# A change to a kernel

A Trainium2 kernel in raw Bass. Each change is traced through the code before it is run; then its result is given, and at the end why.

## The inputs

From the reference program:

~~~python
kernel_name = 'mk_adaln_attn_ffn_d1_seqx_r4_7770c5'
~~~

The reference program's inputs, by name, type and shape:

~~~text
x: float32 [2, 1024, 256]
fside_Bx2_0: float32 [2, 2]
condB_angle: float32 [2]
condB_zX: float32 [2]
condB_zY: float32 [2]
condB_zR: float32 [2]
L0_attn_WQ: float32 [256, 256]
L0_attn_bQ: float32 [256]
L0_attn_WK: float32 [256, 256]
L0_attn_bK: float32 [256]
L0_attn_WV: float32 [256, 256]
L0_attn_bV: float32 [256]
L0_attn_WO: float32 [16, 256]
L0_attn_bO: float32 [256]
L0_ffn_W_router: float32 [256, 8]
L0_ffn_b_router: float32 [8]
L0_ffn_W1: float32 [8, 256, 1024]
L0_ffn_b1: float32 [8, 1024]
L0_ffn_W2: float32 [8, 1024, 256]
L0_ffn_b2: float32 [8, 256]
~~~

## The kernel

This version passes the check below. Parts that the changes do not touch are left out, as marked.

~~~python
from contextlib import ExitStack
import concourse.bass as bass
import numpy as np
from concourse import mybir
ALU = mybir.AluOpType
ACT = mybir.ActivationFunctionType
AX_X = mybir.AxisListType.X
F32 = mybir.dt.float32
BF16 = mybir.dt.bfloat16
I32 = mybir.dt.int32
P = 128
NB, S, D = 2, 1024, 256
H, DH = 16, 16
E, FF = 8, 1024
SB = S // P
NBLK = NB * SB
DC = D // P
FC = FF // P
SHEAR = 192
J = D + 2 * SHEAR
JB = J // P
R = 6
# ... lines 23 to 29 left out
PAD_X = 76
PADW = PAD_X + D
# ... lines 32 to 36 left out
KX = (D - 1) / S
KY = (S - 1) / D
SLOT_TILES = 2 * NB * S // P + E - 1
REGION = NB * S
HG = 4
# ... lines 42 to 51 stand in the diff
OUT_BANK = 3
SIDE_BANK = 4
EARLY_PAIRS = {8: [(0, 7), (1, 7)], 9: [(0, 0), (1, 0)], 10: [(0, 1), (1, 1)], 11: [(0, 5), (1, 5)]}
LATE_PAIRS = {0: [(0, 4), (1, 4)], 1: [(0, 2), (1, 2)], 2: [(0, 6), (1, 6)], 3: [(0, 9), (1, 9)],
# ... lines 56 to 66 stand in the diff
PART_STORES = 16 * 3
N_WEIGHTS = 3 + 2 + 1 + 2 + 1 + 5
QK_CHUNKS = 2 * DC * S // 512
PART_SLOTS = 4
PROJ_BATCH = QK_CHUNKS + SB // 2
PROJECTION_WORDS = NB * S // P * H * (DH + 1) + 2 * 512 + PART_SLOTS * 3 * 256
ARENA = 37636
# ... lines 74 to 85 left out
def constants():
    p = np.arange(P)
    eye = np.eye(P)
    second = np.eye(P, k=1) + np.eye(P, k=-1) - 2 * eye
    first, last = second.copy(), second.copy()
    first[1, 0] = 2
# ... lines 92 to 94 left out
    part = {
# ... lines 96 to 111 left out
class Steps:
    def __init__(self, eng, sem, base=0, hold=None):
        self.eng, self.sem, self.base, self.n = eng, sem, base, 0
        self.hold = hold or eng.wait_ge
    def mark(self, ins):
        ins.then_inc(self.sem, 1)
        self.n += 1
    def wait(self):
        self.hold(self.sem, self.base + self.n)
    def do(self, ins):
        self.mark(ins)
        self.wait()
def build(nc, x, shift, angle, zx, zy, zr, wq, bq, wk, bk, wv, bv, wo, bo, wr, br, w1, b1, w2, b2, consts, out):
    ctx = ExitStack()
    with ctx:
        def sb(name, shape, dt=F32):
            return ctx.enter_context(nc.sbuf_tensor(name, shape, dt))
        def sem(name):
            return ctx.enter_context(nc.semaphore(name))
        def dram(name, shape, dt=F32):
            return nc.dram_tensor(name, shape, dt, kind="Internal").ap()
        padded = dram("padded", [NB * PADH * PADW + PAD_END])
        table = [dram(f"table{b}", [XW * R * J]) for b in range(NB)]
        fracs = dram("fracs", [NB * J * 2])
# ... lines 136 to 141 left out
        def const(name):
            at, width = CONST_AT[name]
            return cst[:, at:at + width]
        ident = const("identity")
# ... lines 146 to 153 left out
        row_bias = sb("row_bias", [P, NBLK, 4])
# ... lines 155 to 190 left out
        arena = sb("arena", [P, ARENA])
        def region(first=0):
            at = [first]
            def tile(shape, dt=F32):
                n = int(np.prod(shape))
                words = n if dt != BF16 else (n + 1) // 2
                flat = arena[:, at[0]:at[0] + words]
                at[0] += words
                assert at[0] <= ARENA, at[0]
                if dt != F32:
                    flat = flat.bitcast(dt)
                names = [f"a{i}" for i in range(len(shape))]
                if len(shape) == 1:
                    return flat
                return flat.rearrange(f"p ({' '.join(names)}) -> p {' '.join(names)}",
                                      **{n_: k for n_, k in zip(names, shape)})
            return tile
# ... lines 208 to 237 left out
        z_t = region(LATE_AT)([S])
        max_parts = region(ARENA - PROJECTION_WORDS - 2 * HG * SB)([2, HG * SB])
        late_at = ARENA - PROJECTION_WORDS + SB * H * (DH + 1)
        x1_words = x1[:].rearrange("p i d -> p (i d)")
# ... lines 242 to 263 stand in the diff
        x_tile = tile([ROW])
        x_t = tile([DC, P])
# ... lines 266 to 273 left out
        psum = ctx.enter_context(nc.psum_tensor("psum", [P, 8, 512], F32))
        banks = [psum[:, i] for i in range(8)]
# ... lines 276 to 296 left out
        warp_dve = sem("warp_dve")
        warp_mixed = sem("warp_mixed")
# ... lines 299 to 306 stand in the diff
        warp_turned = sem("warp_turned")
        xwT_done = sem("xwT_done")
        weights_in = sem("weights_in")
        masks_set = sem("masks_set")
# ... lines 311 to 315 left out
        parts_stored = [sem(f"parts_stored{u}") for u in range(PART_SLOTS)]
        stack_in = [sem(f"stack_in{g}") for g in range(NG)]
# ... lines 318 to 321 left out
        pv_done = sem("pv_done")
        max_scored = sem("max_scored")
        max_read = sem("max_read")
# ... lines 325 to 365 left out
        def warp_stages(eng):
# ... lines 367 to 372 left out
            yield strip_stage(0, JB - 1, JB - 1)
            yield "rows", 1
            yield strip_stage(1, 0, JB)
            with eng.Fori(0, SB // 4) as it:
                for i in range(2):
                    n = JB + 1 + i
# ... lines 379 to 386 stand in the diff
        ROUTE_PLAN = [("turn_du", LAP_ORDER[LAP_ORDER.index(i) + 2]) if what == "turn_du_next" else (what, i)
# ... lines 388 to 405 stand in the diff
            for j, (n, s) in enumerate(PROJECT_AT):
# ... lines 407 to 416 stand in the diff
                if n:
                    at[2].insert(0, ("sum", 0, n - 1))
                if n == NG:
                    for i, s in ((1, 3), (0, 4)):
                        at[s].append(("turn_z", i, 0))
# ... lines 422 to 435 left out
        ATTENTION = attention_plan()
# ... lines 437 to 441 left out
        USE_OF = {}
        for n_, at_ in enumerate(ATTENTION):
# ... lines 444 to 457 left out
        def chunk_of(r):
            qb, kc = (r, 0) if r < 4 else (4 + (r - 4) // 2, (r - 4) % 2)
            return qb, kc, min((qb + 1) * P - kc * 512, 512)
        @block.sync
        def _(sp):
# ... lines 463 to 475 left out
            def parts_are_stored(b, c):
                for u in range(PART_SLOTS):
                    sp.wait_ge(parts_stored[u], PART_STORES * (2 * b + c + 1))
            def load_stack(n, g):
                for kind in range(2):
                    sp.dma_start(stacks[0:KROWS, g, kind],
                                 qk_rows[kind, n * HG:(n + 1) * HG].rearrange("h d i s -> (d i) h s")
                                 ).then_inc(stack_in[g], 16)
# ... lines 484 to 503 left out
            for stage, b, *at in warp_stages(sp):
                if stage == "strip":
# ... lines 506 to 508 left out
                    for k, (x0, w) in enumerate(XBLOCKS):
                        sp.dma_start(table_v[b][x0:x0 + w, :, bass.ds(q * P, P)],
                                     strip[u][0:w, k]).then_inc(strip_stored[u], 16)
                elif stage == "project":
                    store_parts(b, range(PART_SLOTS))
# ... lines 514 to 526 stand in the diff
                    sp.dma_start(stacks[KROWS + i:KROWS + i + 1, bass.ds(g, 1), 0].rearrange("p g h s -> p (g h s)"),
                                 neg_parts[0:HG * SB, i]).then_inc(neg_in, 16)
            def clear_pairs(part):
                rows = E * REGION // NG
                sp.dma_start(pairs_x[bass.ds(part * rows, rows), :].rearrange("(p i two) d -> p i (two d)", p=P, two=2),
                             zeros[:, 0:2 * ROW].unsqueeze(1).broadcast_to([P, rows // P // 2, 2 * ROW])
                             ).then_inc(pairs_cleared, 16)
            def load_w1(e):
                sp.dma_start(w1_all[:, bass.ds(e, 1)].squeeze(1),
# ... lines 536 to 550 stand in the diff
            clear_pairs(0)
            parts_are_stored(1, 1)
            sp.wait_ge(pv_done, (NG - 1) * NS)
            load_stack(2 * NG - 2, NG - 2)
            store_neg(NG, 0)
            clear_pairs(1)
            sp.wait_ge(pv_done, NG * NS)
# ... lines 558 to 587 left out
            for t in range(SLOT_TILES):
# ... lines 589 to 591 left out
                sp.dma_start(x_tile, pairs_x[bass.ds(row, P), :]).then_inc(x_in, 16)
            sp.wait_ge(y_stored, 16 * SLOT_TILES)
            sp.dma_start(out.rearrange("b s d -> (b s) d"), results[P:P + NB * S]).then_inc(all_out, 16)
            sp.wait_ge(all_out, 16)
# ... lines 596 to 603 stand in the diff
            block_base = it * (2 * SLOW_BLOCK) + u * SLOW_BLOCK
# ... lines 605 to 611 stand in the diff
            steps.do(g.tensor_copy(slow_par[:, 4:8], row(row_bias)))
            steps.do(g.tensor_scalar(us, const("column"), par[0], par[2], ALU.mult, ALU.add))
            steps.do(g.tensor_scalar(us, us, -2.0, float(D + 2), ALU.max, ALU.min))
            steps.do(g.tensor_scalar(vs, const("column"), par[1], par[3], ALU.mult, ALU.add))
            steps.do(g.tensor_scalar(vs, vs, -2.0, float(S + 2), ALU.max, ALU.min))
            steps.do(g.memset(ix, float(b * PADH * PADW)))
            for ax, w, pad, width in ((0, us, PAD_X, 1), (1, vs, PAD_Y, PADW)):
                steps.do(g.tensor_copy(slow_i, w))
                steps.do(g.tensor_copy(fl, slow_i))
                steps.do(g.tensor_tensor(ab, fl, w, ALU.subtract))
                steps.do(g.tensor_scalar(ab, ab, 0.0, None, ALU.is_gt))
                steps.do(g.tensor_tensor(fl, fl, ab, ALU.subtract))
                steps.do(g.tensor_tensor(w, w, fl, ALU.subtract))
                steps.do(g.tensor_scalar(w, w, par[4 + 2 * ax + 1], None, ALU.subtract))
                steps.do(g.tensor_scalar(slow_frac[:, :, ax], w, -1.0, None, ALU.add))
                steps.do(g.tensor_scalar(fl, fl, float(pad), None, ALU.add))
                steps.do(g.tensor_scalar(fl, fl, float(width), None, ALU.mult))
                steps.do(g.tensor_tensor(ix, ix, fl, ALU.add))
            steps.do(g.tensor_copy(slow_i, ix))
            steps.do(g.memset(slow_run[:, 0:2], 0.0))
            assert steps.n == SLOW_HEAD, steps.n
            with pool.Fori(0, D) as j:
                inner = Steps(pool, slow_steps[b], block_base + SLOW_HEAD + j * SLOW_POINT, pool_hold)
                inner.do(g.tensor_copy(slow_col, slow_i[:, bass.ds(j, 1)]))
                g.indirect_dma_start(slow_run, None, padded.unsqueeze(0),
                                     bass.IndirectOffsetOnAxis(ap=slow_col, axis=1)).then_inc(slow_landed[b][u], 16)
                pool_hold(slow_landed[b][u], it * (16 * D) + j * 16 + 16)
                for r in range(2):
# ... lines 640 to 645 stand in the diff
            lap = lap_x[:, 2 * i:2 * i + 2]
            eng.tensor_tensor(lap[:, :, 1:D - 1], y[:, :, 0:D - 2], y[:, :, 2:D], ALU.add).then_inc(done, 1)
            eng.tensor_scalar(lap[:, :, 0:1], y[:, :, 1:2], 2.0, None, ALU.mult).then_inc(done, 1)
            eng.tensor_scalar(lap[:, :, D - 1:D], y[:, :, D - 2:D - 1], 2.0, None, ALU.mult).then_inc(done, 1)
        @block.gpsimd
        def _(pool):
# ... lines 652 to 657 left out
            for stage, b, *at in warp_stages(pool):
# ... lines 659 to 669 left out
                elif stage == "taps":
                    pair, = at
                    it = pair - b * SB // 2
# ... lines 673 to 678 left out
                    with pool.If(beyond < 1):
                        steps = Steps(pool, fast_steps[b], it * 4, pool_hold)
                        for u in range(2):
                            blk = pair * 2 + u
# ... lines 683 to 689 left out
                            for d in range(3):
                                for r, words in RUNS:
                                    at_ = (d * 3 + r) * J
# ... lines 693 to 696 left out
                    with pool.If(beyond > 0):
                        for u in range(2):
                            def land(slow_frac):
                                cuts = [i * D // (LANDED // 16) for i in range(LANDED // 16 + 1)]
                                for first, end in zip(cuts, cuts[1:]):
                                    pool.dma_start(frac[u][:, first:end],
                                                   slow_frac[:, first:end]).then_inc(taps_landed[u], 16)
# ... lines 704 to 706 left out
            g_ = nc.gpsimd
            def group_of_v(n):
                b, g = n // NG, n % NG
                if g == 0:
                    pool.wait_ge(v_ready, b + 1)
                    pool.wait_ge(stacks_set, 1)
                if n >= 2:
                    pool.wait_ge(pv_done, (n - 1) * NS)
# ... lines 715 to 773 stand in the diff
            pool.wait_ge(index_ready, NB + 1)
            steep_1 = pool.value_load(steep[0:1, SB:SB + 1], min_val=0, max_val=1)
            with pool.If(steep_1 < 1):
# ... lines 777 to 785 stand in the diff
                pool.wait_ge(halved, QK_CHUNKS + j + 1)
                g_.tensor_tensor(parts[j % PART_SLOTS][:, 2], resid[j % 2], parts[j % PART_SLOTS][:, 1],
                                 ALU.subtract).then_inc(parts_ready, 1)
            def sideways(b):
                for k, i in enumerate(ROW_ORDER):
# ... lines 791 to 819 left out
        def _(act):
# ... lines 821 to 829 left out
            act.dma_start(bv_rows[:], bv.unsqueeze(0).broadcast_to([P, D])).then_inc(weights_in, 16)
            for i, z in enumerate((zx, zy, zr)):
                act.dma_start(z_cols[:, i], z.unsqueeze(0).broadcast_to([P, NB])).then_inc(weights_in, 16)
            act.dma_start(wr_cols[:], wr.rearrange("(c p) e -> p c e", p=P)).then_inc(weights_in, 16)
            act.dma_start(br_row[:], br.unsqueeze(0).broadcast_to([P, E])).then_inc(weights_in, 16)
            act.dma_start(b1_rows[:], b1.rearrange("e (f p) -> (e f) p", p=P)).then_inc(weights_in, 16)
# ... lines 836 to 861 stand in the diff
                    act.wait_ge(strip_stored[u], turn * 48 + 48)
                    for g in range(3):
# ... lines 864 to 869 left out
                elif stage == "taps":
                    pair, = at
                    steps = Steps(act, act_hats, pair * 4)
                    for u in range(2):
                        blk = pair * 2 + u
                        act.wait_ge(taps_landed[u], pair * LANDED + LANDED)
                        act.wait_ge(warp_mixed, blk + 1)
                        for ax in range(2):
                            f = frac[u][:, :, ax]
                            up = row_bias[:, bass.ds(blk, 1), 2 * ax]
                            down = row_bias[:, bass.ds(blk, 1), 2 * ax + 1]
# ... lines 881 to 885 left out
                        for ax in range(2):
                            h = hats[u][:, ax]
                            ins = nc.scalar.activation(h[:, 1], h[:, 3], ACT.Relu, bias=const("ones")[:, 0:1],
                                                       scale=-1.0)
                        ins.then_inc(hats_ready, 1)
                    for u in range(2):
                        blk = pair * 2 + u
                        act.wait_ge(warp_turned, blk + 1)
                        nc.scalar.activation(xwT[:, :, bass.ds(blk * P, P)],
                                             banks[6 + u][:, 0:D].rearrange("p (c q) -> p c q", c=DC),
                                             ACT.Copy).then_inc(xwT_done, 1)
                elif stage == "project":
                    act.wait_ge(weights_in, 16 * N_WEIGHTS)
                    for j in range(QK_CHUNKS):
                        (kind, c, half), n = chunk_place(j), b * QK_CHUNKS + j
                        act.wait_ge(projected, b * PROJ_BATCH + j + 1)
                        if n >= PART_SLOTS:
# ... lines 903 to 911 stand in the diff
            for u in range(2):
                act.wait_ge(strip_stored[u], 48 * (JB + 1))
            for g in range(NG):
# ... lines 915 to 923 stand in the diff
                act.wait_ge(parts_stored[j % PART_SLOTS], PART_STORES * (2 + j // PART_SLOTS))
                nc.scalar.activation(parts[j % PART_SLOTS][:, 0], banks[side_banks(USE_OF["project", j, 1])],
                                     ACT.Identity, bias=bqk[:, kind, c:c + 1]).then_inc(first_parts, 1)
            def exponential(n, s, h):
# ... lines 928 to 931 left out
                if at >= 2:
                    act.wait_ge(pv_done, at - 1)
                act.wait_ge(scored, turn + 1)
                nc.scalar.activation(probs[at % 2][h][:, q0:512], banks[turn % SCORE_BANKS][:, q0:512],
                                     ACT.Exp, scale=DH ** -0.5).then_inc(exp_done, 1)
# ... lines 937 to 942 left out
            def scale(b, k):
# ... lines 944 to 946 left out
                nc.scalar.activation(du[:, rows], x1[:, rows], ACT.Identity,
                                     bias=z_cols[:, 4, b:b + 1], scale=z_cols[:, 3, b:b + 1]).then_inc(scaled, 1)
# ... lines 949 to 988 left out
        def _(pe):
            pe.wait_ge(consts_in, 16)
            t_ = nc.tensor
            def chunk(bank, g, h, r):
                qb, kc, keys = chunk_of(r)
                head = bass.ds(h, 1)
                diagonal = qb // 4 == kc
                ins = t_.matmul(bank[:, 0:keys],
                                stacks[0:KROWS, bass.ds(g, 1), 0, head, qb * P:(qb + 1) * P].squeeze(1).squeeze(1),
                                stacks[0:KROWS, bass.ds(g, 1), 1, head, kc * 512:kc * 512 + keys].squeeze(1).squeeze(1),
                                start=True, stop=not diagonal)
                if diagonal:
                    at_ = qb * P - kc * 512
                    ins = t_.matmul(bank[:, at_:at_ + P], ident_b[:], mask_qk[:], start=False, stop=True)
                return ins
# ... lines 1004 to 1017 left out
            for stage, b, *at in warp_stages(pe):
                if stage == "strip":
                    q, n, u, turn = at
                    pe.wait_ge(band_landed[u], turn * 16 + 16)
                    for g in range(6):
# ... lines 1023 to 1028 left out
                        for r in range(3):
                            at_ = (3 * half + r) * PADW + x0
                            ins = t_.transpose(banks[g][0:w, r * P:(r + 1) * P], band[u][:, at_:at_ + w], ident)
                        ins.then_inc(strips_turned, 1)
                elif stage == "taps":
                    for u in range(2):
                        blk = at[0] * 2 + u
                        pe.wait_ge(warp_mixed, blk + 3)
                        pe.wait_ge(xwT_done, blk + 1)
                        for c in range(DC):
# ... lines 1039 to 1051 stand in the diff
                    pe.wait_ge(strip_act, 3 * 2 * JB + 3)
                    pe.wait_ge(strip_dve, 3 * 2 * JB + 3)
                    for j in range(QK_CHUNKS):
                        project_qk(banks[j], b, j).then_inc(projected, 1)
                    for j in range(SB // 2):
                        pe.wait_ge(proj_read, b * QK_CHUNKS + j + 1)
                        project_v(banks[j], b, j).then_inc(projected, 1)
                    pe.wait_ge(proj_read, (b + 1) * QK_CHUNKS)
# ... lines 1060 to 1065 stand in the diff
                b = m
                bank = banks[side_banks(use)]
                pe.wait_ge(max_read, uses_read_before(use) + 2)
                def read(what_, i_):
                    pe.wait_ge(max_read, USE_OF[what_, i_, b] + 1 + 2)
# ... lines 1071 to 1077 stand in the diff
                elif what == "values":
                    ins = project_v(bank, m, i)
                elif what == "pair":
                    if m not in stacks_read:
                        pe.wait_ge(stack_in[m % NG], STACK_IN * (m // NG + 1))
                        stacks_read.append(m)
                    pair, r = i
# ... lines 1085 to 1097 left out
                elif what == "attend":
                    pe.wait_ge(z_turned, 2 * b + (1 if i >= 2 else 2))
                    for k in range(2):
                        at_ = (2 * i + k) * P
# ... lines 1102 to 1234 left out
        def _(dve):
# ... lines 1236 to 1379 left out
            dve.sem_inc(xwT_done, 2)
# ... lines 1381 to 1388 left out
            def second_part(b, j):
                dve.wait_ge(proj_read, b * QK_CHUNKS + j + 1)
                v.tensor_copy(parts[j % PART_SLOTS][:, 1], resid[j % 2]).then_inc(halved, 1)
            def third_part(b, j):
# ... lines 1393 to 1401 stand in the diff
                                       bv_rows[:].rearrange("p (h d) -> p h d", h=H).unsqueeze(1)
                                       .broadcast_to([P, 2, H, DH]), ALU.add)
            steps.do(v.memset(max_parts, -3.0e38))
            for stage, b, *at in warp_stages(dve):
                if stage == "strip":
                    q, n, u, turn = at
                    dve.wait_ge(strip_stored[u], turn * 48 + 48)
                    for g in range(3, 6):
# ... lines 1410 to 1412 left out
                        v.tensor_copy(strip[u][0:w, k, 3 * half:3 * half + 3],
                                      banks[g][0:w, 0:3 * P].rearrange("p (r q) -> p r q", r=3)).then_inc(strip_dve, 1)
                elif stage == "rows":
                    rows_of(b)
                elif stage == "taps":
                    pair, = at
                    st = Steps(dve, warp_dve, pair * 10)
                    for u in range(2):
                        blk = pair * 2 + u
                        dve.wait_ge(taps_landed[u], pair * LANDED + LANDED)
                        dve.wait_ge(hats_ready, blk + 1)
                        hat = hats[u][:, 0, 0:3].unsqueeze(2).broadcast_to([P, 3, 3, D])
                        st.do(v.tensor_tensor(taps[u], taps[u], hat, ALU.mult))
                        for d in (1, 2):
                            st.do(v.tensor_tensor(taps[u][:, 0], taps[u][:, 0], taps[u][:, d], ALU.add))
                        st.do(v.tensor_tensor(taps[u][:, 0], taps[u][:, 0], hats[u][:, 1, 0:3], ALU.mult))
# ... lines 1429 to 1439 stand in the diff
                            second_part(b, j - 1)
                        if j < QK_CHUNKS:
# ... lines 1442 to 1449 left out
                    for j in range(SB // 2):
                        dve.wait_ge(projected, b * PROJ_BATCH + QK_CHUNKS + j + 1)
                        steps.mark(values_out(banks[j], b, j))
# ... lines 1453 to 1459 stand in the diff
                Steps(dve, max_steps, n * 4).do(v.tensor_tensor(neg_max, max_parts[:, 0], max_parts[:, 1], ALU.max))
                v.tensor_scalar(neg_max, neg_max, -1.0, None, ALU.mult).then_inc(neg_ready, 1)
            def side(what, i, m):
                use = USE_OF[what, i, m]
# ... lines 1464 to 1468 left out
                dve.wait_ge(max_scored, use + 1)
                if what == "turn_w":
                    blk = b * SB + i
                    v.tensor_copy(xwT[:, :, blk * P:(blk + 1) * P],
                                  bank[:, 0:D].rearrange("p (c q) -> p c q", c=DC)).then_inc(max_read, 1)
                elif what == "project":
# ... lines 1475 to 1478 left out
                    v.scalar_tensor_tensor(out=resid[i % 2], in0=bank, scalar=bqk[:, kind, c:c + 1],
                                           in1=parts[i % PART_SLOTS][:, 0], op0=ALU.add,
                                           op1=ALU.subtract).then_inc(max_read, 1)
                elif what == "values":
                    dve.wait_ge(v_cleared, 2)
                    values_out(bank, b, i).then_inc(max_read, 1)
                    if i == SB // 2 - 1:
                        dve.wait_ge(max_read, use + 3)
                        dve.sem_inc(v_ready, 1)
# ... lines 1488 to 1498 stand in the diff
                    st = Steps(dve, max_steps, n * 4 + 1)
                    nr, parts_ = neg_rows[0:HG * SB], neg_parts[0:HG * SB]
                    v.tensor_copy(nr, bank[0:HG * SB, 0:P]).then_inc(max_read, 1)
                    dve.wait_ge(max_read, use + 3)
# ... lines 1503 to 1508 left out
                elif what == "sum":
                    turn = 2 * n + 1 - i
                    st = Steps(dve, norm_steps, turn * 2)
# ... lines 1512 to 1610 left out
            def homes():
                for b in range(NB):
                    for k in range(2):
                        ts(du_rows[:, b * SB:(b + 1) * SB, (ROW - 1) * (1 - k)], const("row"),
# ... lines 1615 to 1622 stand in the diff
                side(*use)
            ts(ex[:, 0], ex[:, 0], float(P - 1), ALU.add, 1.0 / P, ALU.mult)
# ... lines 1625 to 1678 left out
def kernel(**inputs):
# ... lines 1680 to 1683 left out
    for name in _INS:
        a = np.ascontiguousarray(inputs[name])
        arrays[name] = a
        args.append(nc.dram_tensor(name, a.shape, mybir.dt.from_np(a.dtype), kind="ExternalInput").ap())
    arrays["constants"] = constants()
    args.append(nc.dram_tensor("constants", arrays["constants"].shape, F32, kind="ExternalInput").ap())
    args.append(nc.dram_tensor("result", (NB, S, D), F32, kind="ExternalOutput").ap())
# ... lines 1691 to 1693 left out
~~~

## The check

Each version is built for the chip and then run in the instruction-level simulator with its race detector on. The run must end, and the outputs must be finite and agree with the reference within bounds. A version can fail by a data race, a semaphore race, a deadlock, NaN or inf, wrong values, a read of memory that it has not written, or a refusal by the build. The simulator fills memory that was never written with NaN and refuses most reads of bytes that still belong to an earlier tile.

## Change 1, to the kernel above

~~~diff
--- before.py
+++ after.py
@@ -42,10 +42,13 @@
 NG = H // HG
 PRODUCTS = [(0, 0), (0, 1), (0, 2), (1, 0), (1, 1), (2, 0)]
 KROWS = DH * len(PRODUCTS)
-CHUNKS = HG * 12
+CHUNKS = HG * 12 // 2
 STEPS = [(1, 0), (1, 7), (1, 1), (1, 6), (1, 2), (1, 5), (1, 3), (1, 4), (0, 0), (0, 3), (0, 1), (0, 2)]
 NS = len(STEPS)
 LATE_AT = 27648
+PROBS_AT = NG * 2 * HG * S // 2
+V_GROUP_AT = PROBS_AT + 2 * HG * 512
+O_GROUP_AT = V_GROUP_AT + 2 * SB * HG * 32 + HG * SB + P + 3 * P // 2
 MIX_AT, MIX_HATS = 24984, 24984 + 2 * 3 * 2 * 256
 HALF_ENDS = {7: 1, 11: 0}
 SCORE_BANKS = 3
@@ -56,11 +59,11 @@
               4: [(0, 8), (1, 8)], 5: [(0, 3), (1, 3)], 6: [(0, 10), (1, 10)], 7: [(0, 11), (1, 11)]}
 LAST_PAIR = (1, 11)
 ALL_PAIRS = [(pair, r) for r in (0, 7, 1, 5, 4, 2, 6, 9, 8, 3, 10, 11) for pair in range(2)]
-HATS_AT = {3: (0, 2), 4: (0, 6), 5: (0, 10), 6: (1, 2), 7: (1, 8)}
-TURN_AT = [(0, 1), (0, 2), (0, 4), (0, 9), (1, 2), (1, 8), (2, 2), (2, 8)]
-PROJECT_AT = [(2, 8), (2, 9), (2, 10), (2, 11), (3, 0), (3, 0), (3, 1), (3, 1)]
-VALUES_AT = [(3, 2), (3, 2), (3, 3), (3, 3)]
-FIRST_OF_NEXT = (3, 3)
+HATS_AT = {4: (0, 5), 5: (0, 10), 6: (1, 3), 7: (1, 8)}
+FINISH_AT = {2: (0, 2), 3: (0, 7), 4: (1, 0), 5: (1, 5), 6: (1, 10), 7: (2, 3)}
+TURN_AT = [(0, 0), (0, 1), (0, 3), (0, 8), (1, 1), (1, 6), (1, 11), (2, 4)]
+PROJECT_AT = [(2, 4), (2, 5), (2, 6), (2, 7), (2, 8), (2, 9), (2, 10), (2, 11)]
+VALUES_AT = [(3, 0), (3, 0), (3, 1), (3, 1)]
 TURN_STEP = 8
 STACK_IN = 16 * 2
 PART_RUNS = [[(0, 0, 1, 3), (3, 1, 1, 2), (5, 2, 1, 1)], [(0, 0, 3, 1), (3, 0, 2, 1), (5, 0, 1, 1)]]
@@ -242,22 +245,28 @@
         def column(words, at):
             return words[:, at:at + 3 * J].rearrange("p (r j) -> p r j", r=3)[:, :, 0:D]
         late_places = [[(x1_words, 0), (x1_words, 2 * J + D), (arena, MIX_AT)],
-                       [(arena, MIX_AT + 2 * J + D), (arena, late_at), (arena, late_at + 2 * J + D)]]
+                       [(arena, MIX_AT + 2 * J + D), (arena, late_at), (arena, late_at + 2 * J + D)],
+                       [(arena, MIX_AT + 2 * J + D), (arena, PROBS_AT), (arena, PROBS_AT + 2 * J + D)]]
         late_taps = [[column(*place) for place in places] for places in late_places]
         late_words = [[words[:, at:at + 2 * J + D] for words, at in places] for places in late_places]
         late_x1 = x1_words[:, 2 * (2 * J + D):]
         tile = region(late_at + 2 * (2 * J + D))
         late_hats = [[late_x1[:, 0:3 * D].rearrange("p (k d) -> p k d", k=3), region(MIX_HATS)([3, D])],
-                     [tile([3, D]), tile([3, D])]]
-        late_frac = [sb("late_frac", [P, D, 2]), tile([D, 2])]
-        late_warped = [late_x1[:, 3 * D:4 * D], tile([D])]
+                     [tile([3, D]), tile([3, D])],
+                     [region(PROBS_AT + 2 * (2 * J + D))([3, D]), region(O_GROUP_AT)([3, D])]]
+        row_end = sb("row_end", [P, 1])[:]
+        late_frac = [sb("late_frac", [P, D, 2])[:], tile([D, 2]), region(V_GROUP_AT)([D, 2])]
+        late_warped = [late_x1[:, 3 * D:4 * D], tile([D]), region(MIX_HATS + 3 * D)([D])]
         late_slow = []
-        for u in range(2):
-            five, rest = late_words[1 - u][0], late_words[1 - u][1]
-            late_slow.append((five[:, 0:5 * D].rearrange("p (k d) -> p k d", k=5),
-                              rest[:, 0:2 * D].rearrange("p (d t) -> p d t", t=2), rest[:, 2 * D:3 * D].bitcast(I32),
-                              rest[:, 3 * D:3 * D + 8], rest[:, 3 * D + 8:3 * D + 9].bitcast(I32),
-                              rest[:, 3 * D + 9:3 * D + 9 + PADW + 2]))
+        for u in range(3):
+            first, second, third = late_words[u]
+            late_slow.append((third[:, 0:5 * D].rearrange("p (k d) -> p k d", k=5), late_frac[u],
+                              second[:, D:2 * D].bitcast(I32), second[:, J + D:J + D + 8],
+                              second[:, J + D + 8:J + D + 9].bitcast(I32), first[:, D:D + PADW + 2]))
+        def late_place(k):
+            return 2 if k == 1 else k % 2
+        def late_nth(k):
+            return 1 if k < 2 else k // 2 + 1 - k % 2
         du_t = [z_t[:, u * 512:(u + 1) * 512].rearrange("p (r c q) -> p r c q", r=2, c=DC) for u in range(2)]
         tile = region()
         w1_all = tile([E, DC, FF])
@@ -299,8 +308,10 @@
         fast_steps = [sem(f"fast_steps{b}") for b in range(NB)]
         slow_steps = [sem(f"slow_steps{b}") for b in range(NB)]
         slow_landed = [[sem(f"slow_landed{b}{u}") for u in range(2)] for b in range(NB)]
-        late_frac_in = [sem(f"late_frac_in{u}") for u in range(2)]
-        late_taps_in = [sem(f"late_taps_in{u}") for u in range(2)]
+        late_frac_in = [sem(f"late_frac_in{u}") for u in range(3)]
+        late_taps_in = [sem(f"late_taps_in{u}") for u in range(3)]
+        late_summed = sem("late_summed")
+        late_dve = sem("late_dve")
         late_hats_steps = sem("late_hats_steps")
         late_mixed = sem("late_mixed")
         late_steps = sem("late_steps")
@@ -379,8 +390,6 @@
                     yield "strip", 1, it * 2 + (i + 1), it * 2 + n, n % 2, it + n // 2
                     yield "taps", 0, it * 2 + i
             yield "project", 0
-            with eng.Fori(0, HG) as it:
-                yield "maxima", 0, it
         ROUTE_PLAN = ([("lap", i) for i in LAP_ORDER] + [("turn_du", LAP_ORDER[0]), ("turn_du", LAP_ORDER[1])]
                       + [(what, LAP_ORDER[k]) for k in range(2) for what in ("logits", "turn_du_next")]
                       + [("logits", LAP_ORDER[2]), ("logits", LAP_ORDER[3]), ("rank", 0)])
@@ -388,18 +397,16 @@
                       for what, i in ROUTE_PLAN]
         def attention_plan():
             plan = [[[] for _ in STEPS] for _ in range(2 * NG)]
-            late = NG - 1
             for n in range(2 * NG):
                 at = plan[n]
                 for s in range(NS):
-                    if n in (0, NG) and s in LATE_PAIRS:
-                        early = [pair for t in sorted(EARLY_PAIRS) for pair in EARLY_PAIRS[t]]
-                        at[s] += [("pair", early[s], n + 1)] + [("pair", p, n + 1) for p in LATE_PAIRS[s]]
-                    elif n + 1 < 2 * NG and n != late and s in LATE_PAIRS:
+                    if n <= NG and s in LATE_PAIRS:
+                        at[s] += [("pair", p, n + 1) for p in ALL_PAIRS[3 * s:3 * s + 3]]
+                    elif n + 1 < 2 * NG and s in LATE_PAIRS:
                         at[s] += [("pair", p, n + 1) for p in LATE_PAIRS[s]]
-                    elif n + 2 < 2 * NG and n not in (late - 1, late) and s in EARLY_PAIRS:
+                    elif n >= NG and n + 2 < 2 * NG and s in EARLY_PAIRS:
                         at[s] += [("pair", p, n + 2) for p in EARLY_PAIRS[s]]
-                if n + 1 < 2 * NG and n != late:
+                if n + 1 < 2 * NG:
                     at[TURN_STEP].append(("turn_max", 0, n + 1))
             for k, (n, s) in enumerate(TURN_AT):
                 plan[n][s].append(("turn_w", k, 1))
@@ -407,10 +414,6 @@
                 plan[n][s].append(("project", j, 1))
             for j, (n, s) in enumerate(VALUES_AT):
                 plan[n][s].append(("values", j, 1))
-            n, first = FIRST_OF_NEXT
-            for k, pair in enumerate(ALL_PAIRS):
-                plan[n][first + k // 3].append(("pair", (pair[0], pair[1]), n + 1))
-            plan[n][NS - 1].append(("turn_max", 0, n + 1))
             for n in range(2 * NG):
                 at = plan[n]
                 at[10].insert(0, ("sum", 1, n))
@@ -514,13 +517,9 @@
                     for u in range(2):
                         sp.wait_ge(strip_stored[u], 48 * (JB + 1))
                     parts_are_stored(b, 0)
-                    for g in range(2):
-                        load_stack(g, g)
+                    load_stack(0, 0)
                     store_parts(b, range(PART_SLOTS, QK_CHUNKS))
-                    sp.wait_ge(xwT_done, SB + 2)
-                    parts_are_stored(b, 1)
-                    for g in range(2, NG):
-                        load_stack(g, g)
+                    load_stack(1, 1)
             def store_neg(n, g):
                 sp.wait_ge(neg_parted, n + 1)
                 for i in range(3):
@@ -536,15 +535,21 @@
                              w1[bass.ds(e, 1)].squeeze(0).rearrange("(c p) f -> p c f", p=P)).then_inc(experts_in, 16)
             def load_w2(e):
                 sp.dma_start(w2_all[:, e], w2[e].rearrange("(c p) d -> p c d", p=P)).then_inc(experts_in, 16)
-            for g in range(NG - 1):
+            store_neg(0, 0)
+            sp.wait_ge(xwT_done, SB + 2)
+            parts_are_stored(0, 1)
+            for g in range(2, NG):
+                load_stack(g, g)
+            for g in range(1, NG - 1):
                 store_neg(g, g)
             store_parts(1, range(PART_SLOTS))
             store_neg(NG - 1, NG - 1)
             parts_are_stored(1, 0)
-            for g in range(2):
-                sp.wait_ge(pv_done, (g + 1) * NS)
-                load_stack(g + NG, g)
+            sp.wait_ge(pv_done, NS)
+            load_stack(NG, 0)
             store_parts(1, range(PART_SLOTS, QK_CHUNKS))
+            sp.wait_ge(pv_done, 2 * NS)
+            load_stack(NG + 1, 1)
             sp.wait_ge(max_read, USE_OF["turn_w", SB - 1, 1] + 1 + 2)
             sp.dma_start(x1[:].rearrange("p (b i) d -> p b i d", b=NB),
                          x.rearrange("b (i p) d -> p b i d", p=P)).then_inc(x1_in, 16)
@@ -596,8 +601,8 @@
         def pool_hold(semaphore, value):
             nc.gpsimd.wait_ge(semaphore, value)
             nc.gpsimd.sem_inc(pool_held, 1)
-        SLOW_HEAD, SLOW_POINT = 34, 5
-        SLOW_BLOCK = SLOW_HEAD + SLOW_POINT * D
+        SLOW_HEAD, SLOW_POINT = 33, 5
+        SLOW_BLOCK = SLOW_HEAD + SLOW_POINT * D + 1
         def steep_block(pool, b, blk, u, it, columns, words, finish):
             g = nc.gpsimd
             slow, slow_frac, slow_i, slow_par, slow_col, slow_run = words
@@ -605,7 +610,7 @@
             steps = Steps(pool, slow_steps[b], block_base, pool_hold)
             par = [slow_par[:, i:i + 1] for i in range(8)]
             us, vs, fl, ab, ix = (slow[:, i] for i in range(5))
-            for d in range(3):
+            for d in range(2):
                 steps.do(g.memset(columns[d], 0.0))
             row = (lambda a: a[:, bass.ds(blk, 1)].squeeze(1))
             steps.do(g.tensor_copy(slow_par[:, 0:4], row(row_par)))
@@ -640,6 +645,7 @@
                     for d in range(2):
                         inner.do(g.tensor_copy(columns[d][:, r, bass.ds(j, 1)],
                                                slow_run[:, r * PADW + d:r * PADW + d + 1]))
+            Steps(pool, slow_steps[b], block_base + SLOW_BLOCK - 1, pool_hold).do(g.memset(columns[2], 0.0))
             finish(slow_frac)
         def neighbours(eng, b, i, done):
             y = x1[:, b * SB + 2 * i:b * SB + 2 * i + 2]
@@ -715,59 +721,63 @@
                 g_.tensor_copy(v_group[:, n % 2, :, :, 0:DH + 1],
                                v_all[:, b, :, g * HG:(g + 1) * HG]).then_inc(v_group_ready, 1)
             def gather(k):
-                u, blk = k % 2, SB + k
-                g_.indirect_dma_start(late_frac[u][:].rearrange("p d t -> p (d t)"), None, fracs.unsqueeze(0),
+                u, blk = late_place(k), SB + k
+                nth = late_nth(k)
+                if k == 1:
+                    pool.wait_ge(warp_mixed, SB + 2)
+                    pool.wait_ge(xwT_done, SB + 2)
+                if k == 3:
+                    for slot in range(PART_SLOTS):
+                        pool.wait_ge(parts_stored[slot], PART_STORES * 2)
+                g_.indirect_dma_start(late_frac[u].rearrange("p d t -> p (d t)"), None, fracs.unsqueeze(0),
                                       bass.IndirectOffsetOnAxis(ap=frac_index[:, blk:blk + 1], axis=1)
                                       ).then_inc(late_frac_in[u], 16)
-                for d in range(3):
+                for d in (1, 2, 0):
+                    if d == 0 and k >= 2:
+                        pool_hold(late_mixed, k - 1)
                     g_.indirect_dma_start(late_words[u][d], None, table[1].unsqueeze(0),
                                           bass.IndirectOffsetOnAxis(ap=tap_index[:, blk:blk + 1], axis=1),
                                           element_offset=d * R * J).then_inc(late_taps_in[u], 16)
             def steep_gather(k):
-                u = k % 2
+                u = late_place(k)
+                if k == 1:
+                    pool_hold(warp_mixed, SB + 2)
+                    pool_hold(xwT_done, SB + 2)
+                if k == 3:
+                    for slot in range(PART_SLOTS):
+                        pool_hold(parts_stored[slot], PART_STORES * 2)
+                if k >= 2:
+                    pool_hold(late_mixed, k - 1)
                 def land(slow_frac):
-                    pool.dma_start(late_frac[u][:], slow_frac).then_inc(late_frac_in[u], 16)
-                    pool_hold(late_frac_in[u], 16 * (k // 2 + 1))
-                steep_block(pool, 1, SB + k, u, k // 2, late_taps[u], late_slow[u], land)
-            MIX_STEPS = 8
-            def mix(k):
-                u = k % 2
-                steps = Steps(pool, late_steps, k * MIX_STEPS)
+                    pool.dma_start(row_end, late_slow[u][3][:, 0:1]).then_inc(late_frac_in[u], 16)
+                    pool_hold(late_frac_in[u], 16 * late_nth(k))
+                steep_block(pool, 1, SB + k, k % 2, k // 2, late_taps[u], late_slow[u], land)
+            SUM_STEPS = 5
+            def add_up(k):
+                u = late_place(k)
+                steps = Steps(pool, late_steps, k * SUM_STEPS)
                 t = late_taps[u]
-                pool.wait_ge(late_hats_steps, (k + 1) * 8)
+                pool.wait_ge(late_hats_steps, k * 8 + 4)
                 for d in range(3):
                     steps.mark(g_.tensor_tensor(t[d], t[d], late_hats[u][0][:, d:d + 1].broadcast_to([P, 3, D]),
                                                 ALU.mult))
                 steps.wait()
                 for d in (1, 2):
                     steps.do(g_.tensor_tensor(t[0], t[0], t[d], ALU.add))
-                steps.do(g_.tensor_tensor(t[0], t[0], late_hats[u][1], ALU.mult))
-                steps.do(g_.tensor_tensor(t[0][:, 0], t[0][:, 0], t[0][:, 1], ALU.add))
-                if k >= 2:
-                    pool.wait_ge(max_read, USE_OF["turn_w", k - 2, 1] + 1 + 2)
-                steps.do(g_.tensor_tensor(late_warped[u], t[0][:, 0], t[0][:, 2], ALU.add))
-                g_.sem_inc(late_mixed, 1)
+                g_.sem_inc(late_summed, 1)
             def second_batch(fast):
                 ahead = 0
                 for k in range(SB):
+                    while ahead < min(k + 2, SB):
+                        (gather if fast else steep_gather)(ahead)
+                        ahead += 1
                     if fast:
-                        while ahead < min(k + 2 if k else 1, SB):
-                            if ahead == 1:
-                                for u in range(PART_SLOTS):
-                                    pool.wait_ge(parts_stored[u], PART_STORES * 2)
-                            gather(ahead)
-                            ahead += 1
-                        pool.wait_ge(late_taps_in[k % 2], 48 * (k // 2 + 1))
-                    else:
-                        if k == 0:
-                            for u in range(PART_SLOTS):
-                                pool.wait_ge(parts_stored[u], PART_STORES * 2)
-                        steep_gather(k)
-                    mix(k)
+                        pool.wait_ge(late_taps_in[late_place(k)], 48 * late_nth(k))
+                    add_up(k)
                     if k == 1:
                         group_of_v(0)
                         group_of_v(1)
-                    if k == 5:
+                    if k == 6:
                         group_of_v(2)
             for u in range(2):
                 pool.wait_ge(strip_stored[u], 48 * (JB + 1))
@@ -777,9 +787,9 @@
                 second_batch(True)
             with pool.If(steep_1 > 0):
                 second_batch(False)
+            group_of_v(NG - 1)
             pool.wait_ge(late_mixed, SB)
             g_.memset(v_all[:, 1, :, :, DH:DH + 1], 1.0).then_inc(v_cleared, 1)
-            group_of_v(NG - 1)
             for j in range(QK_CHUNKS):
                 pool.wait_ge(max_read, USE_OF["project", j, 1] + 1 + 2)
                 g_.tensor_copy(parts[j % PART_SLOTS][:, 1], resid[j % 2]).then_inc(halved, 1)
@@ -836,26 +846,24 @@
             act.dma_start(wo_rows[0:DH], wo).then_inc(weights_in, 16)
             act.dma_start(wo_rows[DH:DH + 1], bo.unsqueeze(0)).then_inc(weights_in, 16)
             def hat(k, part):
-                u, blk = k % 2, SB + k
+                u, blk = late_place(k), SB + k
                 done = Steps(act, late_hats_steps, k * 8)
+                ax, rest = divmod(part, 2)
+                f, h = late_frac[u][:, :, ax], late_hats[u][ax]
+                up, down = row_bias[:, blk, 2 * ax:2 * ax + 1], row_bias[:, blk, 2 * ax + 1:2 * ax + 2]
                 if part == 0:
-                    act.wait_ge(late_frac_in[u], 16 * (k // 2 + 1))
+                    act.wait_ge(late_frac_in[u], 16 * late_nth(k))
+                    if k == 1:
+                        act.wait_ge(xwT_done, SB + 2)
                     if k >= 2:
                         act.wait_ge(late_mixed, k - 1)
-                if part == 3:
-                    act.wait_ge(late_hats_steps, k * 8 + 6)
-                for ax in range(2):
-                    f, h = late_frac[u][:, :, ax], late_hats[u][ax]
-                    up, down = row_bias[:, blk, 2 * ax:2 * ax + 1], row_bias[:, blk, 2 * ax + 1:2 * ax + 2]
-                    if part == 0:
-                        ins = nc.scalar.activation(h[:, 1], f, ACT.Abs, bias=down)
-                    elif part == 1:
-                        ins = nc.scalar.activation(h[:, 0], f, ACT.Relu, bias=up, scale=-1.0)
-                    elif part == 2:
-                        ins = nc.scalar.activation(h[:, 2], f, ACT.Relu, bias=down)
-                    else:
-                        ins = nc.scalar.activation(h[:, 1], h[:, 1], ACT.Relu, bias=const("ones")[:, 0:1], scale=-1.0)
-                    done.mark(ins)
+                if rest == 0:
+                    done.mark(nc.scalar.activation(h[:, 1], f, ACT.Abs, bias=down))
+                    done.mark(nc.scalar.activation(h[:, 0], f, ACT.Relu, bias=up, scale=-1.0))
+                else:
+                    done.mark(nc.scalar.activation(h[:, 2], f, ACT.Relu, bias=down))
+                    act.wait_ge(late_hats_steps, k * 8 + 4 * ax + 1)
+                    done.mark(nc.scalar.activation(h[:, 1], h[:, 1], ACT.Relu, bias=const("ones")[:, 0:1], scale=-1.0))
             for stage, b, *at in warp_stages(act):
                 if stage == "strip":
                     q, n, u, turn = at
@@ -903,9 +911,10 @@
                             act.wait_ge(parts_stored[j % PART_SLOTS], PART_STORES * (n // PART_SLOTS))
                         nc.scalar.activation(parts[j % PART_SLOTS][:, 0], banks[j], ACT.Identity,
                                              bias=bqk[:, kind, c:c + 1]).then_inc(first_parts, 1)
-                    for part in range(4):
-                        hat(0, part)
-            act.wait_ge(xwT_done, SB + 2)
+                        if j < 4:
+                            hat(0, j)
+            for part in range(4):
+                hat(1, part)
             nc.scalar.activation(v_group.rearrange("p u t h d -> p (u t h d)"),
                                  const("ones")[:, 0:1].broadcast_to([P, 2 * SB * HG * 32]), ACT.Copy,
                                  scale=0.0).then_inc(stacks_set, 1)
@@ -915,9 +924,10 @@
                 nc.scalar.activation(stack_words[KROWS:KROWS + 3, g, 1],
                                      const("ones")[KROWS:KROWS + 3, 0:1].broadcast_to([3, HG * S // 2]), ACT.Copy,
                                      scale=TWO_ONES).then_inc(stacks_set, 1)
-            for k in (1, 2):
+            for k in (2, 3):
                 for part in range(4):
                     hat(k, part)
+            act.wait_ge(late_mixed, 2)
             def first_part(j):
                 kind, c, half = chunk_place(j)
                 act.wait_ge(max_scored, USE_OF["project", j, 1] + 1)
@@ -1039,13 +1049,6 @@
                             ins = t_.transpose(banks[6 + u][:, c * P:(c + 1) * P], warped[u][:, c * P:(c + 1) * P],
                                                ident)
                         ins.then_inc(warp_turned, 1)
-                elif stage == "maxima":
-                    h, = at
-                    pe.wait_ge(stack_in[0], STACK_IN)
-                    pe.wait_ge(masks_set, 3)
-                    for r in range(CHUNKS // HG):
-                        pe.wait_ge(max_read, h * (CHUNKS // HG) + (2 if r < 6 else r - 3))
-                        chunk(banks[r % 6], 0, h, r).then_inc(max_scored, 1)
                 elif stage == "project":
                     pe.wait_ge(weights_in, 16 * N_WEIGHTS)
                     pe.wait_ge(xwT_done, SB * (b + 1) + 2)
@@ -1060,6 +1063,13 @@
                     pe.wait_ge(v_ready, b + 1)
             pe.wait_ge(masks_set, 3)
             stacks_read = [0]
+            pe.wait_ge(stack_in[0], STACK_IN)
+            for i, (pair, r) in enumerate(ALL_PAIRS):
+                if i >= 4:
+                    pe.wait_ge(max_read, i - 4 + 1 + 2)
+                for k in range(2):
+                    ins = chunk(banks[i % 4 * 2 + k], 0, 2 * pair + k, r)
+                ins.then_inc(max_scored, 1)
             def side(what, i, m):
                 use = USE_OF[what, i, m]
                 last = use >= LAST_USES
@@ -1071,7 +1081,7 @@
                 if what == "turn_w":
                     pe.wait_ge(late_mixed, i + 1)
                     for c in range(DC):
-                        ins = t_.transpose(bank[:, c * P:(c + 1) * P], late_warped[i % 2][:, c * P:(c + 1) * P], ident)
+                        ins = t_.transpose(bank[:, c * P:(c + 1) * P], late_warped[late_place(i)][:, c * P:(c + 1) * P], ident)
                 elif what == "project":
                     pe.wait_ge(max_read, USE_OF["turn_w", SB - 1, 1] + 1 + 2)
                     ins = project_qk(bank, m, i)
@@ -1393,9 +1403,19 @@
                 dve.wait_ge(halved, b * QK_CHUNKS + j + 1)
                 v.tensor_tensor(parts[j % PART_SLOTS][:, 2], resid[j % 2], parts[j % PART_SLOTS][:, 1],
                                 ALU.subtract).then_inc(parts_ready, 1)
-            def largest(bank, h, r):
+            def largest(first, pair, r):
                 qb, kc, keys = chunk_of(r)
-                return v.reduce_max(max_parts[:, kc, bass.ds(h * SB + qb, 1)], bank[:, 0:keys], AX_X)
+                part = max_parts[:, kc].rearrange("p (h q) -> p h q", h=HG)
+                return v.reduce_max(part[:, 2 * pair:2 * pair + 2, qb], psum[:, first:first + 2, 0:keys], AX_X)
+            def finish(k):
+                u = late_place(k)
+                t = late_taps[u]
+                st = Steps(dve, late_dve, 2 * k)
+                dve.wait_ge(late_summed, k + 1)
+                dve.wait_ge(late_hats_steps, k * 8 + 8)
+                st.do(v.tensor_tensor(t[0], t[0], late_hats[u][1], ALU.mult))
+                st.do(v.tensor_tensor(t[0][:, 0], t[0][:, 0], t[0][:, 1], ALU.add))
+                v.tensor_tensor(late_warped[u], t[0][:, 0], t[0][:, 2], ALU.add).then_inc(late_mixed, 1)
             def values_out(bank, b, j):
                 return v.tensor_tensor(v_all[:, b, 2 * j:2 * j + 2, :, 0:DH],
                                        bank.rearrange("p (t h d) -> p t h d", t=2, h=H),
@@ -1429,11 +1449,6 @@
                         st.do(v.tensor_tensor(taps[u][:, 0, 0], taps[u][:, 0, 0], taps[u][:, 0, 1], ALU.add))
                         dve.wait_ge(xwT_done, blk + 1)
                         v.tensor_tensor(warped[u], taps[u][:, 0, 0], taps[u][:, 0, 2], ALU.add).then_inc(warp_mixed, 1)
-                elif stage == "maxima":
-                    h, = at
-                    for r in range(CHUNKS // HG):
-                        dve.wait_ge(max_scored, h * (CHUNKS // HG) + r + 1)
-                        largest(banks[r % 6], h, r).then_inc(max_read, 1)
                 elif stage == "project":
                     for j in range(QK_CHUNKS + 1):
                         if j:
@@ -1453,7 +1468,10 @@
                     steps.wait()
                     dve.sem_inc(v_ready, 1)
             dve.wait_ge(xwT_done, SB + 2)
-            steps.do(v.memset(z, 0.0))
+            finish(0)
+            for i, (pair, r) in enumerate(ALL_PAIRS):
+                dve.wait_ge(max_scored, i + 1)
+                largest(i % 4 * 2, pair, r).then_inc(max_read, 1)
             dve.wait_ge(max_read, CHUNKS + 2)
             lg, hot_1, hot_2, cand, both, pos = (rt[:, i] for i in range(6))
             def negate(n):
@@ -1488,11 +1506,8 @@
                         homes()
                 elif what == "pair":
                     pair, r = i
-                    qb, kc, keys = chunk_of(r)
-                    part = max_parts[:, kc].rearrange("p (h q) -> p h q", h=HG)
-                    v.reduce_max(part[:, 2 * pair:2 * pair + 2, qb], psum[:, at:at + 2, 0:keys],
-                                 AX_X).then_inc(max_read, 1)
-                    if i == (ALL_PAIRS[-1] if m == NG else LAST_PAIR):
+                    largest(at, pair, r).then_inc(max_read, 1)
+                    if i == LAST_PAIR:
                         dve.wait_ge(max_read, use + 3)
                         negate(m)
                 elif what == "turn_max":
@@ -1615,8 +1630,13 @@
                            float(S // 2 + b * S + P), ALU.add)
             negate(0)
             side("turn_max", 0, 0)
-            for at_ in ATTENTION:
-                for uses in at_:
+            finish(1)
+            steps.do(v.memset(z, 0.0))
+            for n, at_ in enumerate(ATTENTION):
+                for s, uses in enumerate(at_):
+                    for k, where in FINISH_AT.items():
+                        if where == (n, s):
+                            finish(k)
                     for use in uses:
                         side(*use)
             for use in LAST_PLAN:
~~~

### Trace

1. Hunks in order.
- Constants: `CHUNKS` 48 to 24. New `PROBS_AT`, `V_GROUP_AT`, `O_GROUP_AT`. New `FINISH_AT`; other schedule tables moved.
- Late buffers: third place (`late_words[2]`, hats, frac, warped), new `row_end`, `late_slow` relaid, `late_place`/`late_nth`.
- Semaphores: `late_frac_in` and `late_taps_in` become three each; `late_summed` and `late_dve` are new.
- The "maxima" stage becomes an unrolled pair loop over PSUM banks 0-7; the attention plan is simplified.
- SP: the place of the stack loads among the part stores and waits changes.
- Steep path: memset of `columns[2]` moved to the end, `SLOW_HEAD` 33.
- Pool: `gather` reordered, `mix` split into `add_up` on Pool and `finish` on DVE.
- ACT: `hat` goes axis by axis; hats 0, 1 and 3 are issued earlier.
- PE and DVE: pair loop before attention, `finish` placed by table, memset of `z` moved.

2. Place arithmetic. k=0 gives place 0, nth 1. k=1 gives place 2, nth 1. k=2 gives place 0, nth 2. k=3 gives place 1, nth 3//2+1-1=1. k=7 gives place 1, nth 3. Every `16 * late_nth(k)` and `48 * late_nth(k)` equals the increments made on that place so far, so the counts agree.

3. Does place 2 fit? `PROBS_AT`=16384 and `V_GROUP_AT`=20480. The two taps take 3072 words, and hats[0] at 19456 runs to 20224, below 20480. The fraction takes 20480-20992. `O_GROUP_AT`=20480+2048+32+128+192=22880, and hats[1] ends at 23648, below `MIX_AT` 24984. `MIX_HATS`=28056, so `late_warped[2]` is 28824-29080. `max_parts` starts at 37636-8448-64=29124. These do not overlap.

4. Places 1 and 2 share `MIX_AT + 2 * J + D` for d=0. The gather of k=3 with d=0 comes after `pool_hold(late_mixed, k - 1)`, value 2, which is finish(1). ACT's `act.wait_ge(late_mixed, 2)` stands before the exponentials that write probs. Those two reuses are ordered.

5. Steep scratch. `third[:, 0:1280]` covers columns[2], whose memset now follows the loop. second[256:512] and second[896:905] lie in the gaps 256-640 and 896-1280; first[256:590] lies in a gap too. Head count: 2 memsets, 2 copies, 4 `tensor_scalar` steps, 1 memset, 22 for the two axes, 2 more: 33. `SLOW_BLOCK` adds 1 for the final memset. The fraction is written in place, and its readers wait on the `row_end` DMA, issued after Pool held each step.

6. Pair loop. PE issues pair i into banks `i % 4 * 2` and +1; from i=4 it waits max_read ≥ i-1, that is base 2 plus i-3 reads, so pair 0 is read before pair 4 overwrites it. The last, i=23, waits 22 (20 reads). DVE waits `max_scored` i+1. The first pairs follow `v_ready`, after the projection banks were read. No bank is touched by two engines here.

7. Hat counts. Part 0 marks 2 (Abs, Relu), part 1 marks 2: axis 0 is complete at k*8+4. Parts 2 and 3 read `late_frac[u][:, :, 1]` and end at k*8+8. The inner wait k*8+4*ax+1 covers the Abs before h[:, 1] is rewritten. Calls go in order of k: 0 in the project stage, then 1, 2, 3, then `HATS_AT` 4-7.

8. Deadlock question. `finish(0)` on DVE waits `late_summed` 1. Pool first passes gather(1), whose waits `warp_mixed` and `xwT_done` at SB+2 are met by batch 0. ACT issues hats 0 in project 0, before DVE's pair loop. gather(2) then holds `late_mixed` 1 from finish(0), which needs only add_up(0) and hats 0. finish(1) follows `side("turn_max", 0, 0)`; Pool's add_up(1) waits only for hats 1, which ACT issues right after the project stage. No cycle in the printed lines.

9. Who protects `late_frac[0]` from the gather of k=2? In the fast loop, trip k=0 issues gather(0) and gather(1), waits for the taps, and runs `add_up(0)`. Its wait is `pool.wait_ge(late_hats_steps, k * 8 + 4)`, value 4, axis 0 only; the removed `mix` waited (k+1)*8, value 8. Trip k=1 has ahead=2 < 3, so gather(2) runs before add_up(1). Its first DMA writes `late_frac[u]` with u=0. The hold on `late_mixed` stands inside `for d in (1, 2, 0)`, at d=0, after that DMA has been issued.

10. What ACT may still be doing: `hat(0, 2)` and `hat(0, 3)`, steps 5-8, whose Abs, Relu(up) and Relu(down) read `late_frac[0][:, :, 1]`. They sit at j=2 and j=3 of the project stage, behind `act.wait_ge(projected, ...)`. Pool, between count 4 and the DMA, waits only for its own `late_steps`. The k=2 extras apply to neither branch: `k == 1` waits concern batch 0's warp, `k == 3` the part stores. Nothing orders the write after these reads.

11. Does a later wait close it for later trips? gather(4) runs after add_up(2), which waited 20; hats of 2 axis 1 are 21-24. The latest `late_mixed` hold is 2, from gather(3). Since finish(2) gives value 3, the hole repeats. gather(5) follows add_up(3), wait 28, hold `late_mixed` 3; hats 3 run to 32. By the hat counts alone, place 1 shows the same gap.

12. The other early gathers, d=1 and d=2, overwrite taps read only by `add_up`, whose `steps.do` waits closed them on Pool. d=0 and the hats are held by `late_mixed`. On the steep path `pool_hold(late_mixed, k - 1)` stands before everything, so that branch is ordered.

13. Weighing. Slot counts, space and bank use hold. The unordered pair is the indirect DMA into `late_frac[0]` (k=2) against ACT's axis-1 hat reads of k=0, on the fast branch. Five Pool operations make the actual overlap unlikely in time, so values could still be right, but no semaphore orders the two. Which branch the inputs take is not printed. The forecast is a data race reported by the detector.

Verdict before the run: it fails with a data race (chance of passing: 27 in 100).

### Result

The version failed with a data race.

~~~text
RaceCondition: Single-core race (core 0)
WRITE(late_frac) without proper synchronization with prior op READ(late_frac) which is Activation instruction #129, but this WRITE is only synchronized with Activation instructions through #124. The current op is SDMA packets on SWDGE queue 0 (qPoolDynamic) engines 0,1,2,3,4,5,6,7,8,9,10,11,12,13,14,15 (#50 on engine 0).
Prior Instruction I-4873 : ACT Activation out=[dt.float32@arena_set+28568:[[37636, 128], [1, 256]]] in=[dt.float32@late_frac_set+1:[[512, 128], [2, 256]], dt.float32@row_bias_set+35:[[64, 128], [1, 1]], 1, 0] func=ActivationFunctionType.Relu  update:S[late_hats_steps]++1
Current Instruction I-2370 :  PL DMACopy out=[dt.float32@late_frac_set:[[512, 128], [1, 512]]] in=[dt.float32@fracs_set:[[1, 1], [1, 2560]], dt.int32@frac_index_set+10:[[16, 128], [1, 1]], R[Pool_last_index_2368]] queue=qPoolDynamic mode=Copy oob_is_err=True cce_op=AluOpType.bypass single_packet=False ant_dge_precooked=False  update:S[late_frac_in0]+=16
~~~

## Trying a fix

Steps 9 to 11 found this fault. The message's write is the k=2 fraction DMA into `late_frac`; its prior read, Activation instruction #129, is the axis-1 Relu of `hat(0, ...)` with offset +1, while Pool is ordered only through #124. The repair must wait for every hat of k-2 before each fraction DMA.

~~~diff
--- before.py
+++ after.py
@@ -730,4 +730,6 @@
                     for slot in range(PART_SLOTS):
                         pool.wait_ge(parts_stored[slot], PART_STORES * 2)
+                if k >= 2:
+                    pool.wait_ge(late_hats_steps, (k - 1) * 8)
                 g_.indirect_dma_start(late_frac[u].rearrange("p d t -> p (d t)"), None, fracs.unsqueeze(0),
                                       bass.IndirectOffsetOnAxis(ap=frac_index[:, blk:blk + 1], axis=1)
~~~

The count (k - 1) * 8 covers all eight hat steps of k-2, the previous user of the place for k=2 and k≥4; for k=3 it is harmless. It adds no cycle: the later hold on `late_mixed` k-1 needs `finish(k - 2)`, which already waits for that hat count. No increment or space total changes. The remaining risk is a second race, which the first report would have hidden, in the rebuilt schedule or the reused places. Chance of passing: 77 in 100.

The patched version failed with a data race.

~~~text
RaceCondition: Single-core race (core 0)
WRITE(arena) without proper synchronization with prior op READ(arena) which is Activation instruction #141, but this WRITE is only synchronized with Activation instructions through #139.
Prior Instruction I-4903 : ACT Activation out=[dt.float32@arena_set+23392:[[37636, 128], [1, 256]]] in=[dt.float32@arena_set+20481:[[37636, 128], [2, 256]], dt.float32@row_bias_set+39:[[64, 128], [1, 1]], 1, 0] func=ActivationFunctionType.Relu  update:S[late_hats_steps]++1
Current Instruction I-4906 : ACT Activation out=[dt.float32@arena_set+20480:[[37636, 128], [1, 2048]]] in=[dt.float32@cst_set+1468:[[1597, 128], [0, 2048]], 0, 0, 0] func=ActivationFunctionType.Copy  update:S[stacks_set]++1
~~~

### A second try, on top of the first

The first cause held: the `late_frac` race is gone, and another that it hid shows. The prior read takes arena+20481 with stride 2, which is `late_frac[2]` at `V_GROUP_AT`, axis 1, and writes 22880+512=23392: the Relu(down) of `hat(1, 3)`, step 15. The current write is the zeroing of `v_group`, 20480 to 22528. Both are ACT instructions, but issue order does not show that the read is complete before the write starts. The inner wait, 8+4+1=13, covers only the Abs, #139; the Relu(up) is #140 and this read #141. Placing `late_frac[2]` over `v_group` and calling `hat(1, part)` just before the zeroing set it off. The zeroing must follow all 16 hat steps. A wait there keeps the placement, and Pool's copies into `v_group` inherit it through `stacks_set`. Other reuses of place 2 follow `late_mixed` 2, which `finish(1)` raises after count 16.

~~~diff
--- before.py
+++ after.py
@@ -918,4 +918,5 @@
             for part in range(4):
                 hat(1, part)
+            act.wait_ge(late_hats_steps, 16)
             nc.scalar.activation(v_group.rearrange("p u t h d -> p (u t h d)"),
                                  const("ones")[:, 0:1].broadcast_to([P, 2 * SB * HG * 32]), ACT.Copy,
~~~

Count 16 is the sum of hats 0 and 1, all issued by ACT before the new wait, so the wait ends as soon as they complete and closes no cycle. Hats 2 come after it, so no later increment can fill the count. Space and other semaphores stay as they were. The remaining risk is a further reuse of arena words, such as the neighbours of `O_GROUP_AT` or the `z` buffer, whose accesses stand partly in left-out lines. Chance of passing: 75 in 100.

The patched version passed the check.

The last run confirms both waits together; the patched version was not run on a chip. The patch cures both races, though "every hat" and "must follow all 16 hat steps" are too strong: the last fraction read is a block's seventh step, so 15 would do for the zeroing. At k=3 the count 16 guards no earlier user of place 1. "Other reuses of place 2" rests partly on left-out lines about `O_GROUP_AT`.

## Why change 1 failed

The deciding rule is in the code and the messages: a buffer last read by a compute instruction is rewritten by another instruction only after a wait or an explicit drain covering that read. Before the change, `mix(k)` waited for `(k + 1) * 8` before the next gather on its place, and that count also protected the fractions.

The second race needs one more rule: between two compute instructions of ACT, issue order does not stand for the earlier one's completion. Before the change there was no third place, so no late fraction lay under `v_group`, and ACT waited only for `xwT_done` at SB + 2 before its zeroing. The new `late_frac[2]` gave those words a reader on the same engine.

The Trainium skill's overview calls the engines independent processors whose unsynchronized access to the same memory is a hazard. A chip could therefore compute hats of block 8 from block 10's fractions, depending on timing (not run).

The trace in hindsight. Steps 9 and 10 decided the first race: the wait value 4 in `add_up(0)`, the hold placed after the fraction DMA, and axis-1 reads at counts 5 to 7. Step 11's counts recount correctly, 20 against 21-24 for `gather(4)` and 28 against 29-32 for `gather(5)`; the hold in the patched version covers both. Step 3 placed the third fraction at `V_GROUP_AT`, but the trace did not go on to ACT's zeroing of `v_group`, which is where the second race stood. Step 12's "so that branch is ordered" holds only for the rewriting by Pool: `hat(1, part)` reads `late_frac[2]` before the zeroing on either branch, so the steep branch lacked that order too. Step 6's "No bank is touched by two engines here" is true only as "at the same time", since PE writes each bank and DVE then reads it. Step 13 left open which branch the inputs take; the reported `fracs_set` DMA shows that the fast branch ran. Its remark that the overlap is unlikely in time is a guess that the results do not settle.

To carry over. When a consumer's wait is lowered to the part of a producer's work it needs, check whether the old, larger count also protected the producer's input buffer against its next DMA. Check too that any replacement hold stands before the first write to that buffer, and that a buffer newly laid over another has its last read waited for before the other is written, even by the same engine.
